# Spacing out the GpSimd queue's later row gathers with short scratch-buffer memsets

A Trainium2 kernel in raw Bass, reviewed for correctness before it was run.

## The reference

~~~python
import numpy as np
import jax
import jax.numpy as jnp
def _softmax(x, axis=-1):
    return jax.nn.softmax(x, axis=axis)
def _gelu(x):
    return jax.nn.gelu(x, approximate=True)
def _silu(x):
    return jax.nn.silu(x)
def _sigmoid(x):
    return jax.nn.sigmoid(x)
def _layernorm(x, axis=-1, eps=1e-05):
    m = jnp.mean(x, axis=axis, keepdims=True)
    v = jnp.var(x, axis=axis, keepdims=True)
    return (x - m) / jnp.sqrt(v + eps)
def _scatter_add(tgt, idx, src, axis=0):
    return tgt.at[idx].add(src)
def _segment_sum(src, seg, n):
    return jax.ops.segment_sum(src, seg, n)
kernel_name = 'mk_dlrm_tower_d1_rec_r8_4334e6'
def setup_inputs(seed: int=0):
    np.random.seed(seed)
    _w = jnp.asarray
    def _rec_inputs():
        import jax
        import jax.numpy as jnp
        _tk = jax.random.key(seed)
        dense_ctx = jax.random.normal(jax.random.fold_in(_tk, 190), (512, 16), jnp.float32)
        ids = jnp.stack([jax.random.randint(jax.random.fold_in(_tk, 200 + f), (512,), 0, v, jnp.int32) for f, v in enumerate([125000, 12500, 12500, 1250, 12500, 1000, 12500, 1250, 1250, 12500, 1000, 12500, 1000, 1250, 12500, 1250, 1250, 1250, 1250, 12500, 1250, 1250, 1250, 1000, 1000, 1000, 1250])], axis=1)
        tbl_0 = 0.05 * jax.random.normal(jax.random.fold_in(_tk, 500 + 0), (125000, 128), jnp.float32)
        tbl_1 = 0.05 * jax.random.normal(jax.random.fold_in(_tk, 500 + 1), (12500, 128), jnp.float32)
        tbl_2 = 0.05 * jax.random.normal(jax.random.fold_in(_tk, 500 + 2), (12500, 128), jnp.float32)
        tbl_3 = 0.05 * jax.random.normal(jax.random.fold_in(_tk, 500 + 3), (1250, 128), jnp.float32)
        tbl_4 = 0.05 * jax.random.normal(jax.random.fold_in(_tk, 500 + 4), (12500, 128), jnp.float32)
        tbl_5 = 0.05 * jax.random.normal(jax.random.fold_in(_tk, 500 + 5), (1000, 128), jnp.float32)
        tbl_6 = 0.05 * jax.random.normal(jax.random.fold_in(_tk, 500 + 6), (12500, 128), jnp.float32)
        tbl_7 = 0.05 * jax.random.normal(jax.random.fold_in(_tk, 500 + 7), (1250, 128), jnp.float32)
        tbl_8 = 0.05 * jax.random.normal(jax.random.fold_in(_tk, 500 + 8), (1250, 128), jnp.float32)
        tbl_9 = 0.05 * jax.random.normal(jax.random.fold_in(_tk, 500 + 9), (12500, 128), jnp.float32)
        tbl_10 = 0.05 * jax.random.normal(jax.random.fold_in(_tk, 500 + 10), (1000, 128), jnp.float32)
        tbl_11 = 0.05 * jax.random.normal(jax.random.fold_in(_tk, 500 + 11), (12500, 128), jnp.float32)
        tbl_12 = 0.05 * jax.random.normal(jax.random.fold_in(_tk, 500 + 12), (1000, 128), jnp.float32)
        tbl_13 = 0.05 * jax.random.normal(jax.random.fold_in(_tk, 500 + 13), (1250, 128), jnp.float32)
        tbl_14 = 0.05 * jax.random.normal(jax.random.fold_in(_tk, 500 + 14), (12500, 128), jnp.float32)
        tbl_15 = 0.05 * jax.random.normal(jax.random.fold_in(_tk, 500 + 15), (1250, 128), jnp.float32)
        tbl_16 = 0.05 * jax.random.normal(jax.random.fold_in(_tk, 500 + 16), (1250, 128), jnp.float32)
        tbl_17 = 0.05 * jax.random.normal(jax.random.fold_in(_tk, 500 + 17), (1250, 128), jnp.float32)
        tbl_18 = 0.05 * jax.random.normal(jax.random.fold_in(_tk, 500 + 18), (1250, 128), jnp.float32)
        tbl_19 = 0.05 * jax.random.normal(jax.random.fold_in(_tk, 500 + 19), (12500, 128), jnp.float32)
        tbl_20 = 0.05 * jax.random.normal(jax.random.fold_in(_tk, 500 + 20), (1250, 128), jnp.float32)
        tbl_21 = 0.05 * jax.random.normal(jax.random.fold_in(_tk, 500 + 21), (1250, 128), jnp.float32)
        tbl_22 = 0.05 * jax.random.normal(jax.random.fold_in(_tk, 500 + 22), (1250, 128), jnp.float32)
        tbl_23 = 0.05 * jax.random.normal(jax.random.fold_in(_tk, 500 + 23), (1000, 128), jnp.float32)
        tbl_24 = 0.05 * jax.random.normal(jax.random.fold_in(_tk, 500 + 24), (1000, 128), jnp.float32)
        tbl_25 = 0.05 * jax.random.normal(jax.random.fold_in(_tk, 500 + 25), (1000, 128), jnp.float32)
        tbl_26 = 0.05 * jax.random.normal(jax.random.fold_in(_tk, 500 + 26), (1250, 128), jnp.float32)
        _rk = jax.random.fold_in(_tk, 7)
        W_top1 = 0.0521996 * jax.random.normal(jax.random.fold_in(_tk, 801), (367, 512), jnp.float32)
        W_top2 = 0.0441942 * jax.random.normal(jax.random.fold_in(_tk, 802), (512, 256), jnp.float32)
        W_top3 = 0.0625 * jax.random.normal(jax.random.fold_in(_tk, 803), (256, 1), jnp.float32)
        b_top1 = jnp.zeros((512,), jnp.float32)
        b_top2 = jnp.zeros((256,), jnp.float32)
        return (dense_ctx, ids, tbl_0, tbl_1, tbl_2, tbl_3, tbl_4, tbl_5, tbl_6, tbl_7, tbl_8, tbl_9, tbl_10, tbl_11, tbl_12, tbl_13, tbl_14, tbl_15, tbl_16, tbl_17, tbl_18, tbl_19, tbl_20, tbl_21, tbl_22, tbl_23, tbl_24, tbl_25, tbl_26, W_top1, b_top1, W_top2, b_top2, W_top3)
    dense_ctx, ids, tbl_0, tbl_1, tbl_2, tbl_3, tbl_4, tbl_5, tbl_6, tbl_7, tbl_8, tbl_9, tbl_10, tbl_11, tbl_12, tbl_13, tbl_14, tbl_15, tbl_16, tbl_17, tbl_18, tbl_19, tbl_20, tbl_21, tbl_22, tbl_23, tbl_24, tbl_25, tbl_26, W_top1, b_top1, W_top2, b_top2, W_top3 = _rec_inputs()
    def _L0_rec_setup():
        import jax, jax.numpy as jnp
        import numpy as np
        NUM_FEATURES = 27
        EMBED_DIM = 128
        BATCH = 4096
        key = jax.random.key(seed)
        inputs = jax.random.normal(key, (BATCH, NUM_FEATURES, EMBED_DIM), dtype=jnp.float32)
        return {'inputs': inputs}
    _L0_rec_all = _L0_rec_setup()
    _L0_rec_in = {k: v for k, v in _L0_rec_all.items() if k in ()}
    del _L0_rec_all
    return {'dense_ctx': dense_ctx, 'ids': ids, 'tbl_0': tbl_0, 'tbl_1': tbl_1, 'tbl_2': tbl_2, 'tbl_3': tbl_3, 'tbl_4': tbl_4, 'tbl_5': tbl_5, 'tbl_6': tbl_6, 'tbl_7': tbl_7, 'tbl_8': tbl_8, 'tbl_9': tbl_9, 'tbl_10': tbl_10, 'tbl_11': tbl_11, 'tbl_12': tbl_12, 'tbl_13': tbl_13, 'tbl_14': tbl_14, 'tbl_15': tbl_15, 'tbl_16': tbl_16, 'tbl_17': tbl_17, 'tbl_18': tbl_18, 'tbl_19': tbl_19, 'tbl_20': tbl_20, 'tbl_21': tbl_21, 'tbl_22': tbl_22, 'tbl_23': tbl_23, 'tbl_24': tbl_24, 'tbl_25': tbl_25, 'tbl_26': tbl_26, 'W_top1': W_top1, 'b_top1': b_top1, 'W_top2': W_top2, 'b_top2': b_top2, 'W_top3': W_top3}
def reference(dense_ctx, ids, tbl_0, tbl_1, tbl_2, tbl_3, tbl_4, tbl_5, tbl_6, tbl_7, tbl_8, tbl_9, tbl_10, tbl_11, tbl_12, tbl_13, tbl_14, tbl_15, tbl_16, tbl_17, tbl_18, tbl_19, tbl_20, tbl_21, tbl_22, tbl_23, tbl_24, tbl_25, tbl_26, W_top1, b_top1, W_top2, b_top2, W_top3):
    import jax
    import jax.numpy as jnp
    def _L0_rec_ref(inputs):
        import jax, jax.numpy as jnp
        import numpy as np
        NUM_FEATURES = 27
        EMBED_DIM = 128
        BATCH = 4096
        interactions = jnp.einsum('bnd,bmd->bnm', inputs, inputs)
        n = inputs.shape[1]
        i, j = jnp.triu_indices(n, k=1)
        return interactions[:, i, j]
    e = jnp.stack([tbl_0[ids[:, 0]], tbl_1[ids[:, 1]], tbl_2[ids[:, 2]], tbl_3[ids[:, 3]], tbl_4[ids[:, 4]], tbl_5[ids[:, 5]], tbl_6[ids[:, 6]], tbl_7[ids[:, 7]], tbl_8[ids[:, 8]], tbl_9[ids[:, 9]], tbl_10[ids[:, 10]], tbl_11[ids[:, 11]], tbl_12[ids[:, 12]], tbl_13[ids[:, 13]], tbl_14[ids[:, 14]], tbl_15[ids[:, 15]], tbl_16[ids[:, 16]], tbl_17[ids[:, 17]], tbl_18[ids[:, 18]], tbl_19[ids[:, 19]], tbl_20[ids[:, 20]], tbl_21[ids[:, 21]], tbl_22[ids[:, 22]], tbl_23[ids[:, 23]], tbl_24[ids[:, 24]], tbl_25[ids[:, 25]], tbl_26[ids[:, 26]]], axis=1)
    z = _L0_rec_ref(e)
    z = z.reshape(z.shape[0], -1)
    h = jnp.concatenate([z, dense_ctx], axis=1)
    h = jnp.maximum(h @ W_top1 + b_top1, 0.0)
    h = jnp.maximum(h @ W_top2 + b_top2, 0.0)
    y = h @ W_top3
    return y
_drawn_inputs = setup_inputs
def setup_inputs(seed=0):
    import zlib
    import numpy as np
    out = dict(_drawn_inputs(seed))
    spreads = {'b_top1': (0.0, 0.1), 'b_top2': (0.0, 0.1)}
    factors = {}
    for name, (base, spread) in spreads.items():
        noise = np.random.default_rng([zlib.crc32(name.encode()), seed]).standard_normal(out[name].shape)
        drawn = base * np.exp(spread * noise) if base else spread * noise
        out[name] = jnp.asarray(drawn.astype(out[name].dtype))
    for name, factor in factors.items():
        out[name] = (out[name] * factor).astype(out[name].dtype)
    return out
~~~

## The kernel before

This version passed the check below.

~~~python
import concourse.bass as bass
from concourse import mybir
from contextlib import ExitStack
def dlrm_tower(nc, dense_rows, ids, picked_ids, gathered_tables, picked_tables,
               w1_chunks, b1_cols, w2, b2_cols, w3_cols, out):
    fp32 = mybir.dt.float32
    fp32r = mybir.dt.float32r
    i32 = mybir.dt.int32
    ALU = mybir.AluOpType
    ACT = mybir.ActivationFunctionType
    P = 128
    FG = len(gathered_tables)
    FP, B = picked_ids.shape
    F = FG + FP
    D = gathered_tables[0].shape[1]
    T = B // P
    S = 4
    G = P // S
    Q = 32
    QUADS = [list(range(f, min(f + 4, FG))) for f in range(0, FG, 4)]
    NQ = len(QUADS)
    GB = 4
    GU = 2 * GB
    U = G // GU
    J = F - 1
    W = (J - TAIL) // 2
    DN = dense_rows.shape[0]
    BLOCK_ROWS = [W * W, W * W, W * W, J * TAIL]
    ROWS = BLOCK_ROWS[:3] + [BLOCK_ROWS[3] + DN]
    NC = len(ROWS)
    N1 = w2.shape[0] // P
    N2 = w2.shape[1] // P
    ORDER = [0, 2, 1, 3]
    V = P
    CH = [t.shape[0] // V for t in picked_tables]
    CM = max(CH)
    WARM_UP = 10
    BY_ACT = [1 if CH[k] == min(CH) or k % 2 else 2 for k in range(FP)]
    TABLES = 3
    RING = 10
    LAG = 2
    DURING_PICKS = FP - LAG
    ctx = ExitStack()
    with ctx:
        def sb(name, shape, dt=fp32):
            return ctx.enter_context(nc.sbuf_tensor(name, shape, dt))
        def pb(name, shape, dt=fp32):
            return ctx.enter_context(nc.psum_tensor(name, shape, dt))
        def sem(name):
            return ctx.enter_context(nc.semaphore(name))
        ids_sb = sb("ids_sb", [P, T, FG], i32)
        pick_ids = sb("pick_ids", [V, TABLES, B], i32)
        row_int = sb("row_int", [V, 2, CM], i32)
        row_no = sb("row_no", [V, 2, CM])
        table = sb("table", [V, TABLES, CM, D])
        parts = sb("parts", [V, 2, 2, CM, D], fp32r)
        hot = sb("hot", [V, 2, CM, B], fp32r)
        ident = sb("ident", [P, P])
        rows = sb("rows", [P, RING, 4, D])
        ET = sb("ET", [P, T, G, S, Q])
        gram = sb("gram", [P, 2, J, G])
        zT = sb("zT", [P, T, NC, P])
        w1_sb = sb("w1_sb", [P, NC, N1 * P])
        w2_sb = sb("w2_sb", [P, N1, N2 * P])
        w3_sb = sb("w3_sb", [P, N2])
        b1_sb = sb("b1_sb", [P, N1])
        b2_sb = sb("b2_sb", [P, N2])
        h1 = sb("h1", [P, N1, P])
        h2 = sb("h2", [P, N2, P])
        y_sb = sb("y_sb", [1, B])
        psT = pb("psT", [P, 2, 4, P])
        psG = pb("psG", [P, 2, 2, 512])
        psH = pb("psH", [P, 2, 4, P])
        def h1_psum(t, n):
            return psG[:, n // 2, n % 2, 0:P] if t == T - 1 else psH[:, n // 2, n % 2, :]
        def h2_psum(t, n):
            return psH[:, n, 2, :] if t == T - 1 else psH[:, 0, 2 + n, :]
        def y_psum(t):
            return psH[0:1, 0 if t == T - 1 else 1, 3, :]
        psP = psG[:, :, 0, :]
        blocks = nc.dram_tensor("pair_blocks", (T, 2, P, W * G), fp32, kind="Internal").ap()
        tail = nc.dram_tensor("pair_tail", (T, P, TAIL * G), fp32, kind="Internal").ap()
        ids_in = sem("ids_in")
        ident_zero = sem("ident_zero")
        ident_ready = sem("ident_ready")
        pad_zero = sem("pad_zero")
        gram_zero = sem("gram_zero")
        w1_in = sem("w1_in")
        w2_in = sem("w2_in")
        small_in = sem("small_in")
        dense_in = sem("dense_in")
        gathered = [[sem(f"gathered_{t}_{q}") for q in range(NQ)] for t in range(T)]
        pick_ids_in = [sem(f"pick_ids_in_{k}") for k in range(FP)]
        row_int_ready = sem("row_int_ready")
        row_no_ready = sem("row_no_ready")
        table_in = [sem(f"table_in_{k}") for k in range(FP)]
        distance_ready = sem("distance_ready")
        last_hot_ready = sem("last_hot_ready")
        hot_ready = sem("hot_ready")
        high_ready = sem("high_ready")
        first_half_ready = sem("first_half_ready")
        low_ready = sem("low_ready")
        filled = sem("filled")
        picked = sem("picked")
        picked_out = sem("picked_out")
        et_dve = sem("et_dve")
        et_act = sem("et_act")
        multiplied = sem("multiplied")
        gram_dve = sem("gram_dve")
        gram_act = sem("gram_act")
        blocks_out = [[sem(f"blocks_out_{t}_{b}") for b in range(2)] for t in range(T)]
        tail_out = [sem(f"tail_out_{t}") for t in range(T)]
        chunk_in = [[sem(f"chunk_in_{t}_{c}") for c in range(NC)] for t in range(T)]
        l1_done = sem("l1_done")
        l2_done = sem("l2_done")
        l3_done = sem("l3_done")
        h1_dve = sem("h1_dve")
        h1_act = sem("h1_act")
        h2_dve = sem("h2_dve")
        h2_act = sem("h2_act")
        y_ready = sem("y_ready")
        out_done = sem("out_done")
        def row_number(k, c):
            return row_no[:, int(CH[k] != min(CH)), c:c + 1]
        BY_DVE = [n < DURING_PICKS or n % 2 == 0 for n in range(T * NQ)]
        def wait_copied(eng, n):
            if sum(BY_DVE[:n]):
                eng.wait_ge(et_dve, sum(BY_DVE[:n]))
            if n - sum(BY_DVE[:n]):
                eng.wait_ge(et_act, n - sum(BY_DVE[:n]))
        def quad_views(n):
            fs = QUADS[n % NQ]
            return (ET[:, n // NQ, :, :, fs[0]:fs[-1] + 1],
                    psT[:, n % 2, 0:len(fs), :].rearrange("d f (s g) -> d g s f", s=S))
        def unit_views(m, s, banks):
            t, u = divmod(m, U)
            src = psG[Q * s:Q * s + J, m % 2, banks, 0:GB * S * J].rearrange(
                "i b (g c) -> i b g c", c=S * J)[:, :, :, J * s:J * (s + 1)]
            dst = gram[Q * s:Q * s + J, t % 2, :, GU * u:GU * (u + 1)].rearrange("i j (b g) -> i b g j", g=GB)
            return dst[:, banks], src
        UNIT_BANKS = [[slice(0, 2)]] * (T * U - 1) + [[slice(0, 1), slice(1, 2)]]
        def units(t):
            return [("unit", U * t + u) for u in range(U)]
        def quads(a, b):
            return [("quad", n) for n in range(a, b)]
        def mlp(t):
            return [("layer1", t), ("layer2", t), ("layer2_end", t)]
        steps = units(0) + quads(DURING_PICKS, DURING_PICKS + 1) + units(1) + quads(DURING_PICKS + 1, 3 * NQ) + mlp(0)
        steps += quads(3 * NQ, 3 * NQ + 1) + units(2) + [("layer3", 0)] + quads(3 * NQ + 1, 3 * NQ + 2) + mlp(1)
        steps += quads(3 * NQ + 2, 4 * NQ) + [("layer3", 1)] + units(3)
        steps += mlp(2) + [("chunk", 0), ("chunk", 1), ("layer3", T - 2), ("chunk", 2), ("chunk", 3),
                           ("relu1", T - 1), ("layer2", T - 1), ("layer3", T - 1)]
        block = ctx.enter_context(nc.Block())
        @block.sync
        def _(sp):
            sp.dma_start(ids_sb[:, :, :], ids).then_inc(ids_in, 16)
            for k in range(FP):
                if k >= TABLES:
                    sp.wait_ge(hot_ready, sum(CH[:k - TABLES + 1]) - sum(BY_ACT[:k - TABLES + 1]))
                    sp.wait_ge(last_hot_ready, sum(BY_ACT[:k - TABLES + 1]))
                if k >= 1:
                    sp.dma_start(pick_ids[:, k % TABLES, :], picked_ids[k].partition_broadcast(V)
                                 ).then_inc(pick_ids_in[k], 16)
                if k >= TABLES:
                    sp.wait_ge(low_ready, k - TABLES + 1)
                sp.dma_start(table[:, k % TABLES, 0:CH[k], :],
                             picked_tables[k].rearrange("(p c) d -> p c d", c=CH[k])).then_inc(table_in[k], 16)
            sp.dma_start(w1_sb[:, :, :], w1_chunks).then_inc(w1_in, 16)
            sp.dma_start(zT[BLOCK_ROWS[3]:ROWS[3], :, 3, :],
                         dense_rows.rearrange("k (t p) -> k t p", p=P)).then_inc(dense_in, 16)
            sp.dma_start(w2_sb[:, :, :], w2.rearrange("(k p) n -> p k n", p=P)).then_inc(w2_in, 16)
            sp.dma_start(b1_sb[:, :], b1_cols).then_inc(small_in, 16)
            sp.dma_start(b2_sb[:, :], b2_cols).then_inc(small_in, 16)
            sp.dma_start(w3_sb[:, :], w3_cols).then_inc(small_in, 16)
            def read_rows(t, c, block, i0, ni, w):
                src = block.rearrange("(s i) (j g) -> s i j g", s=S, g=G)[:, i0:i0 + ni, :, :].rearrange(
                    "s i j g -> (i j) s g")
                sp.dma_start(zT[0:ni * w, t, c, :].rearrange("r (s g) -> r s g", s=S), src
                             ).then_inc(chunk_in[t][c], 16)
            for t in range(T):
                sp.wait_ge(gram_dve, U * (t + 1))
                sp.wait_ge(gram_act, U * (t + 1))
                for b in range(2):
                    sp.dma_start(blocks[t, b], gram[:, t % 2, W * b:W * (b + 1), :].rearrange("p j g -> p (j g)")
                                 ).then_inc(blocks_out[t][b], 16)
                sp.dma_start(tail[t], gram[:, t % 2, 2 * W:J, :].rearrange("p j g -> p (j g)")
                             ).then_inc(tail_out[t], 16)
                sp.wait_ge(blocks_out[t][0], 16)
                read_rows(t, 0, blocks[t, 0], 0, W, W)
                sp.wait_ge(blocks_out[t][1], 16)
                read_rows(t, 1, blocks[t, 1], 0, W, W)
                read_rows(t, 2, blocks[t, 1], W, W, W)
                sp.wait_ge(tail_out[t], 16)
                read_rows(t, 3, tail[t], 0, J, TAIL)
            sp.wait_ge(y_ready, T)
            sp.dma_start(out.rearrange("b o -> o b"), y_sb[:, :]).then_inc(out_done, 16)
            sp.wait_ge(out_done, 16)
        @block.gpsimd
        def _(pool):
            pool.memset(ident[:, :], 0.0).then_inc(ident_zero, 1)
            pool.wait_ge(ident_zero, 1)
            pool.affine_select(out=ident[:, :], in_=ident[:, :], compare_op=ALU.not_equal, fill=1.0, base=0,
                               pattern=[[-1, P]], channel_multiplier=1).then_inc(ident_ready, 1)
            for x, chunks in enumerate((min(CH), max(CH))):
                pool.iota(row_int[:, x, :], pattern=[[1, CM]], base=0, channel_multiplier=chunks
                          ).then_inc(row_int_ready, 1)
            pool.wait_ge(ids_in, 16)
            for n in range(T * NQ):
                t, q = divmod(n, NQ)
                if n >= RING:
                    pool.wait_ge(filled, n - RING + 1)
                for x, f in enumerate(QUADS[q]):
                    pool.indirect_dma_start(
                        out=rows[:, n % RING, x, :], out_offset=None, in_=gathered_tables[f],
                        in_offset=bass.IndirectOffsetOnAxis(ap=ids_sb[:, t, f:f + 1], axis=0),
                    ).then_inc(gathered[t][q], 16)
        @block.tensor
        def _(pe):
            def transposes(n):
                t, q = divmod(n, NQ)
                pe.wait_ge(gathered[t][q], 16 * len(QUADS[q]))
                if n >= 2:
                    wait_copied(pe, n - 1)
                for x, f in enumerate(QUADS[q]):
                    last = pe.transpose(psT[:, n % 2, x, :], rows[:, n % RING, x, :], ident[:, :])
                last.then_inc(filled, 1)
            def pick(k):
                if k >= 2:
                    pe.wait_ge(picked_out, k - 1)
                for x, ready in enumerate((high_ready, low_ready)):
                    if k == 0 and x == 0:
                        pe.wait_ge(first_half_ready, 1)
                    else:
                        pe.wait_ge(ready, k + 1)
                    for c in range(CH[k]):
                        if k == 0 and x == 0 and c == CH[k] // 2:
                            pe.wait_ge(high_ready, 1)
                        if x == 0:
                            own = CH[k] - BY_ACT[k]
                            if c < own:
                                pe.wait_ge(hot_ready, sum(CH[:k]) - sum(BY_ACT[:k]) + c + 1)
                            else:
                                pe.wait_ge(last_hot_ready, sum(BY_ACT[:k]) + c - own + 1)
                        last = pe.matmul(psP[:, k % 2, :], parts[:, k % 2, x, c, :], hot[:, k % 2, c, :],
                                         start=x == 0 and c == 0, stop=x == 1 and c == CH[k] - 1)
                last.then_inc(picked, 1)
            def product_unit(m):
                t, u = divmod(m, U)
                if u == 0:
                    wait_copied(pe, NQ * (t + 1))
                if m == 0:
                    pe.wait_ge(picked_out, FP)
                if m >= 2:
                    pe.wait_ge(gram_dve, m - 1)
                    pe.wait_ge(gram_act, m - 1)
                for x in range(GU):
                    group = ET[:, t, GU * u + x, :, :]
                    stationary = group.rearrange("d s f -> d (s f)")[:, 0:Q * (S - 1) + J]
                    o = psG[0:Q * (S - 1) + J, m % 2, x // GB, S * J * (x % GB):S * J * (x % GB + 1)]
                    last = pe.matmul(o, stationary, group[:, :, 1:F], start=True, stop=True)
                    if x + 1 in [GB * banks.stop for banks in UNIT_BANKS[m]]:
                        last.then_inc(multiplied, 1)
            def layer1(t):
                for c in range(NC):
                    pe.wait_ge(chunk_in[t][c], 16)
                if t == 0:
                    pe.wait_ge(w1_in, 16)
                    pe.wait_ge(dense_in, 16)
                else:
                    pe.wait_ge(y_ready, t)
                for n in range(N1):
                    for c in range(NC):
                        last = pe.matmul(psH[:, n // 2, n % 2, :], w1_sb[0:ROWS[c], c, P * n:P * (n + 1)],
                                         zT[0:ROWS[c], t, c, :], start=c == 0, stop=c == NC - 1)
                    if n % 2 == 1:
                        last.then_inc(l1_done, 1)
            def last_layer1(c):
                if c == 0:
                    pe.wait_ge(gram_dve, U * T)
                    pe.wait_ge(gram_act, U * T)
                pe.wait_ge(chunk_in[T - 1][c], 16)
                for n in ORDER:
                    last = pe.matmul(psG[:, n // 2, n % 2, 0:P], w1_sb[0:ROWS[c], c, P * n:P * (n + 1)],
                                     zT[0:ROWS[c], T - 1, c, :], start=c == 0, stop=c == NC - 1)
                    if c == NC - 1:
                        last.then_inc(l1_done, 1)
            def layer2(t, outputs):
                if t == 0:
                    pe.wait_ge(w2_in, 16)
                if t < T - 1:
                    pe.wait_ge(h1_dve, 2 * (t + 1))
                if t < T - 1:
                    order = [(k, n) for n in outputs for k in range(N1)]
                else:
                    order = [(k, n) for n in outputs for k in ORDER]
                first, end = order[0][0], order[-1][0]
                for k, n in order:
                    pe.wait_ge(h1_dve if k < 2 else h1_act, 2 * t + 1 + k % 2)
                    last = pe.matmul(h2_psum(t, n), w2_sb[:, k, P * n:P * (n + 1)], h1[:, k, :],
                                     start=k == first, stop=k == end)
                    if k == end:
                        last.then_inc(l2_done, 1)
            def layer3(t):
                if t == 0:
                    pe.wait_ge(small_in, 48)
                for k in range(N2):
                    if k == 1 and t == T - 1:
                        pe.wait_ge(h2_act, 1)
                    else:
                        pe.wait_ge(h2_dve, N2 * t + k + 1)
                    last = pe.matmul(y_psum(t), w3_sb[:, k:k + 1], h2[:, k, :], start=k == 0, stop=k == N2 - 1)
                last.then_inc(l3_done, 1)
            pe.wait_ge(ident_ready, 1)
            for x in range(WARM_UP):
                pe.matmul(psH[:, 0, 0, :], ident[:, :], ident[:, :], start=True, stop=True)
            for x in range(FP):
                pick(x)
                if x >= LAG:
                    transposes(x - LAG)
            pe.wait_ge(pad_zero, T)
            for step, x in steps:
                if step == "unit":
                    product_unit(x)
                elif step == "quad":
                    transposes(x)
                elif step == "layer1":
                    layer1(x)
                elif step == "layer2":
                    layer2(x, range(1 if x < T - 1 else N2))
                elif step == "layer2_end":
                    layer2(x, range(1, N2))
                elif step == "layer3":
                    layer3(x)
                elif step == "chunk":
                    last_layer1(x)
        @block.vector
        def _(dve):
            def quad_copy(n):
                if BY_DVE[n]:
                    dve.wait_ge(filled, n + 1)
                    dve.tensor_copy(*quad_views(n)).then_inc(et_dve, 1)
            def make_hot(k):
                dve.wait_ge(pick_ids_in[k], 16)
                if k >= 2:
                    dve.wait_ge(picked, k - 1)
                for c in range(CH[k] - BY_ACT[k]):
                    dve.tensor_scalar(hot[:, k % 2, c, :], pick_ids[:, k % TABLES, :], row_number(k, c), None, ALU.is_equal
                                      ).then_inc(hot_ready, 1)
            def split_low(k):
                dve.wait_ge(high_ready, k + 1)
                dve.tensor_tensor(parts[:, k % 2, 1, 0:CH[k], :], table[:, k % TABLES, 0:CH[k], :],
                                  parts[:, k % 2, 0, 0:CH[k], :], ALU.subtract).then_inc(low_ready, 1)
            def unit_copies(m):
                if m // U >= 2:
                    dve.wait_ge(blocks_out[m // U - 2][0], 16)
                    dve.wait_ge(blocks_out[m // U - 2][1], 16)
                    dve.wait_ge(tail_out[m // U - 2], 16)
                for x, banks in enumerate(UNIT_BANKS[m]):
                    dve.wait_ge(multiplied, m + x + 1)
                    dve.tensor_copy(*unit_views(m, 0, banks))
                    last = dve.tensor_copy(*unit_views(m, 1, banks))
                last.then_inc(gram_dve, 1)
            def relu1(t):
                for n in range(2):
                    dve.wait_ge(l1_done, 2 * t + 1 + (2 * n if t == T - 1 else 0))
                    dve.tensor_scalar(h1[:, n, :], h1_psum(t, n), b1_sb[:, n:n + 1], 0.0, ALU.add, ALU.max
                                      ).then_inc(h1_dve, 1)
            def relu2(t):
                if t < T - 1:
                    dve.wait_ge(l2_done, N2 * (t + 1))
                else:
                    dve.wait_ge(l2_done, N2 * t + 1)
                for n in range(N2 if t < T - 1 else 1):
                    dve.tensor_scalar(h2[:, n, :], h2_psum(t, n), b2_sb[:, n:n + 1], 0.0, ALU.add, ALU.max
                                      ).then_inc(h2_dve, 1)
            def take_y(t):
                dve.wait_ge(l3_done, t + 1)
                dve.tensor_copy(y_sb[:, P * t:P * (t + 1)], y_psum(t)).then_inc(y_ready, 1)
            dve.memset(gram[:, :, :, :].rearrange("p b j g -> p (b j g)"), 0.0).then_inc(gram_zero, 1)
            dve.wait_ge(row_no_ready, 1)
            for k in range(FP):
                make_hot(k)
                split_low(k)
                if k >= 1 + LAG:
                    quad_copy(k - 1 - LAG)
            quad_copy(DURING_PICKS - 1)
            dve.wait_ge(small_in, 48)
            for step, x in steps:
                if step == "unit":
                    unit_copies(x)
                elif step == "quad":
                    quad_copy(x)
                elif step in ("layer1", "relu1"):
                    relu1(x)
                elif step == "layer2_end" or step == "layer2" and x == T - 1:
                    relu2(x)
                elif step == "layer3":
                    take_y(x)
        @block.scalar
        def _(act):
            def quad_copy(n):
                if not BY_DVE[n]:
                    act.wait_ge(filled, n + 1)
                    act.copy(*quad_views(n)).then_inc(et_act, 1)
            def pick_copy(k):
                act.wait_ge(picked, k + 1)
                act.copy(ET[:, :, :, :, FG + k], psP[:, k % 2, :].rearrange("d (t s g) -> d t g s", t=T, s=S)
                         ).then_inc(picked_out, 1)
            def split_high(k):
                act.wait_ge(table_in[k], 16)
                if k >= 2:
                    act.wait_ge(picked, k - 1)
                half = CH[k] // 2
                if k == 0:
                    act.copy(parts[:, k % 2, 0, 0:half, :], table[:, k % TABLES, 0:half, :]).then_inc(first_half_ready, 1)
                    act.copy(parts[:, k % 2, 0, half:CH[k], :], table[:, k % TABLES, half:CH[k], :]).then_inc(high_ready, 1)
                else:
                    act.copy(parts[:, k % 2, 0, 0:CH[k], :], table[:, k % TABLES, 0:CH[k], :]).then_inc(high_ready, 1)
            def make_last_hot(k):
                act.wait_ge(pick_ids_in[k], 16)
                chunks = range(CH[k] - BY_ACT[k], CH[k])
                for c in chunks:
                    act.activation(hot[:, k % 2, c, :], pick_ids[:, k % TABLES, :], ACT.Abs, bias=row_number(k, c),
                                   scale=-1.0).then_inc(distance_ready, 1)
                for x, c in enumerate(chunks):
                    act.wait_ge(distance_ready, sum(BY_ACT[:k]) + x + 1)
                    act.activation(hot[:, k % 2, c, :], hot[:, k % 2, c, :], ACT.Relu, bias=1.0, scale=-1.0
                                   ).then_inc(last_hot_ready, 1)
            def zero_pads(t):
                act.wait_ge(gram_zero, 1)
                act.copy(ET[:, t, :, :, F:Q].rearrange("d g s f -> d (g s) f"),
                         gram[:, 0, 0:S * (Q - F), :].rearrange("d f g -> d (f g)").rearrange(
                             "d (x f) -> d x f", f=Q - F)).then_inc(pad_zero, 1)
            def unit_copies(m):
                if m // U >= 2:
                    act.wait_ge(blocks_out[m // U - 2][0], 16)
                    act.wait_ge(blocks_out[m // U - 2][1], 16)
                    act.wait_ge(tail_out[m // U - 2], 16)
                for x, banks in enumerate(UNIT_BANKS[m]):
                    act.wait_ge(multiplied, m + x + 1)
                    act.copy(*unit_views(m, 2, banks))
                    last = act.copy(*unit_views(m, 3, banks))
                last.then_inc(gram_act, 1)
            def relu1(t):
                for n in range(2, 4):
                    act.wait_ge(l1_done, 2 * t + 2 + (2 * (n - 2) if t == T - 1 else 0))
                    act.activation(h1[:, n, :], h1_psum(t, n), ACT.Relu, bias=b1_sb[:, n:n + 1]).then_inc(h1_act, 1)
            def last_relu2():
                act.wait_ge(l2_done, N2 * T)
                act.activation(h2[:, 1, :], h2_psum(T - 1, 1), ACT.Relu, bias=b2_sb[:, 1:2]).then_inc(h2_act, 1)
            act.dma_start(pick_ids[:, 0, :], picked_ids[0].partition_broadcast(V)).then_inc(pick_ids_in[0], 16)
            act.wait_ge(row_int_ready, 2)
            act.copy(row_no[:, :, :], row_int[:, :, :]).then_inc(row_no_ready, 1)
            act.wait_ge(row_no_ready, 1)
            split_high(0)
            make_last_hot(0)
            for x in range(FP):
                if x + 1 < FP:
                    split_high(x + 1)
                    make_last_hot(x + 1)
                pick_copy(x)
                if x >= LAG:
                    quad_copy(x - LAG)
                if x < T:
                    zero_pads(x)
            act.wait_ge(small_in, 48)
            act.wait_ge(gram_zero, 1)
            for step, x in steps:
                if step == "unit":
                    unit_copies(x)
                elif step == "quad":
                    quad_copy(x)
                elif step in ("layer1", "relu1"):
                    relu1(x)
                elif step == "layer2" and x == T - 1:
                    last_relu2()
def feature_order(sizes, picked):
    by_size = sorted(range(len(sizes)), key=lambda f: (-sizes[f], f))
    gather, pick = by_size[:-picked], by_size[-picked:]
    return gather, pick[::-1]
def chunk_rows(features, n_dense):
    n = len(features)
    w = (n - 1 - TAIL) // 2
    def pair(i, j):
        a, b = sorted((features[i], features[j]))
        return a * n - a * (a + 1) // 2 + b - a - 1 if i < j else -1
    chunks = [[pair(i, j) for i in range(w) for j in range(1, w + 1)],
              [pair(i, j) for i in range(w) for j in range(w + 1, 2 * w + 1)],
              [pair(i, j) for i in range(w, 2 * w) for j in range(w + 1, 2 * w + 1)],
              [pair(i, j) for i in range(n - 1) for j in range(n - TAIL, n)]]
    chunks[3] += [n * (n - 1) // 2 + x for x in range(n_dense)]
    return [c + [-1] * (128 - len(c)) for c in chunks]
PICKED = 12
TAIL = 4
def kernel(**inputs):
    import numpy as np
    import concourse.bacc as bacc
    from concourse.bass_utils import run_bass_kernel_spmd
    def columns(v):
        return np.ascontiguousarray(np.asarray(v).reshape(-1, 128).T)
    ids = np.asarray(inputs["ids"])
    n_dense = inputs["dense_ctx"].shape[1]
    gather, pick = feature_order([inputs[f"tbl_{f}"].shape[0] for f in range(ids.shape[1])], PICKED)
    w1 = np.asarray(inputs["W_top1"])
    w1_chunks = np.zeros((128, 4, w1.shape[1]), w1.dtype)
    for c, chunk in enumerate(chunk_rows(gather + pick, n_dense)):
        for p, row in enumerate(chunk):
            if row >= 0:
                w1_chunks[p, c] = w1[row]
    arrays = {
        "in_dense": np.ascontiguousarray(np.asarray(inputs["dense_ctx"]).T),
        "in_ids": np.ascontiguousarray(ids[:, gather].reshape(-1, 128, len(gather)).transpose(1, 0, 2)),
        "in_picked_ids": np.ascontiguousarray(ids[:, pick].T),
        "in_w1": w1_chunks,
        "in_b1": columns(inputs["b_top1"]),
        "in_w2": np.ascontiguousarray(inputs["W_top2"]),
        "in_b2": columns(inputs["b_top2"]),
        "in_w3": columns(inputs["W_top3"]),
    }
    for f in gather + pick:
        table = np.asarray(inputs[f"tbl_{f}"])
        if f in pick:
            table = np.concatenate([table, np.zeros((-len(table) % 128, table.shape[1]), table.dtype)])
        arrays[f"in_tbl_{f}"] = np.ascontiguousarray(table)
    nc = bacc.Bacc("TRN2", target_bir_lowering=False, num_devices=1)
    aps = {name: nc.dram_tensor(name, a.shape, mybir.dt.from_np(a.dtype), kind="ExternalInput").ap()
           for name, a in arrays.items()}
    out = nc.dram_tensor("out_y", (ids.shape[0], 1), mybir.dt.float32, kind="ExternalOutput").ap()
    dlrm_tower(nc, aps["in_dense"], aps["in_ids"], aps["in_picked_ids"],
               [aps[f"in_tbl_{f}"] for f in gather], [aps[f"in_tbl_{f}"] for f in pick],
               aps["in_w1"], aps["in_b1"], aps["in_w2"], aps["in_b2"], aps["in_w3"], out)
    r = run_bass_kernel_spmd(nc, [arrays], core_ids=[0])
    return r.results[0]["out_y"]
~~~

## The change

The GpSimd queue issues 60 indirect row gathers, and the later ones compete with other DMA traffic on the same 16 engines. From the ninth quad on, the change puts a short memset of a private 256-column scratch tile after each gather, so that the gathers leave the queue at a slower pace. Each memset waits for the previous one through a new semaphore, so the scratch tile is never written twice at once. Results are meant to stay the same; only the issue timing of the gathers moves.

~~~diff
--- before.py
+++ after.py
@@ -39,8 +39,9 @@
     TABLES = 3
     RING = 10
     LAG = 2
     DURING_PICKS = FP - LAG
+    PAUSE = 256
     ctx = ExitStack()
     with ctx:
         def sb(name, shape, dt=fp32):
             return ctx.enter_context(nc.sbuf_tensor(name, shape, dt))
@@ -55,8 +56,9 @@
         table = sb("table", [V, TABLES, CM, D])
         parts = sb("parts", [V, 2, 2, CM, D], fp32r)
         hot = sb("hot", [V, 2, CM, B], fp32r)
         ident = sb("ident", [P, P])
+        pause = sb("pause", [P, PAUSE])
         rows = sb("rows", [P, RING, 4, D])
         ET = sb("ET", [P, T, G, S, Q])
         gram = sb("gram", [P, 2, J, G])
         zT = sb("zT", [P, T, NC, P])
@@ -80,8 +82,9 @@
         psP = psG[:, :, 0, :]
         blocks = nc.dram_tensor("pair_blocks", (T, 2, P, W * G), fp32, kind="Internal").ap()
         tail = nc.dram_tensor("pair_tail", (T, P, TAIL * G), fp32, kind="Internal").ap()
         ids_in = sem("ids_in")
+        paused = sem("paused")
         ident_zero = sem("ident_zero")
         ident_ready = sem("ident_ready")
         pad_zero = sem("pad_zero")
         gram_zero = sem("gram_zero")
@@ -204,8 +207,9 @@
             for x, chunks in enumerate((min(CH), max(CH))):
                 pool.iota(row_int[:, x, :], pattern=[[1, CM]], base=0, channel_multiplier=chunks
                           ).then_inc(row_int_ready, 1)
             pool.wait_ge(ids_in, 16)
+            pauses = 0
             for n in range(T * NQ):
                 t, q = divmod(n, NQ)
                 if n >= RING:
                     pool.wait_ge(filled, n - RING + 1)
@@ -213,8 +217,13 @@
                     pool.indirect_dma_start(
                         out=rows[:, n % RING, x, :], out_offset=None, in_=gathered_tables[f],
                         in_offset=bass.IndirectOffsetOnAxis(ap=ids_sb[:, t, f:f + 1], axis=0),
                     ).then_inc(gathered[t][q], 16)
+                    if n >= DURING_PICKS - 2:
+                        if pauses:
+                            pool.wait_ge(paused, pauses)
+                        pool.memset(pause[:, :], 0.0).then_inc(paused, 1)
+                        pauses += 1
         @block.tensor
         def _(pe):
             def transposes(n):
                 t, q = divmod(n, NQ)
~~~

## The check

The check is the build for the chip, then a run in the instruction-level simulator with its race detector on. The run must end, and the outputs must be finite and agree with the reference within bounds. The ways it can end:

A. it passes
B. a data race: two accesses to the same memory (SBUF, PSUM or DRAM) that nothing orders, a PSUM bank conflict among them
C. a semaphore race: a wait that different increments can meet, or an increment or clear that is not ordered with a wait and can change what the wait sees
D. deadlock or hang: instructions wait on each other for ever, whether the build finds the cycle, the simulator stops, or the run times out
E. NaN or inf turns up in an output or on the way
F. wrong values: finite, but they differ from the reference by more than the check allows
G. a read of memory that was never written or still holds another tile's data, or an access out of bounds
H. the build refuses the kernel: no space, an operand or instruction that the hardware rules do not allow, or a check of the builder such as low-precision accumulation
I. the chip stops the program with an error

## The review, before the run

With 27 features and `PICKED = 12`, FG is 15, T is 4 and NQ is 4, with quads of 4, 4, 4 and 3 features. `DURING_PICKS` is 12 − 2 = 10, so the guard `n >= DURING_PICKS - 2` holds for n = 8 to 15. These are all quads of the last two batch tiles, which gives 2 × 15 = 30 memsets.

**Scratch tile `pause`.** Only `pool.memset(pause[:, :], 0.0)` writes it and nothing reads it. Two successive writes come from one engine. From the second memset on, `pool.wait_ge(paused, pauses)` stands in front. `pauses` is incremented after each memset is issued, so memset k+1 waits for exactly k completions. That closes the write-after-write even if same-engine order alone does not count. No NaN can escape from the tile, because no instruction reads it.

**Semaphore `paused`.** It has one producer and one waiter, both on the GpSimd queue. When the wait asks for value k, exactly k increments have been issued and all are needed, so no different set of increments can meet it. The values go 1, 2, …, 29 and the semaphore ends at 30. The thirtieth increment has no wait behind it. It can matter only at the close of the block, and that memset is issued long before `sp.wait_ge(out_done, 16)` can pass, because the last tile's pair products, layers and store come after it. This unawaited last memset deserves the least trust, but nothing later touches its bytes or its semaphore.

**Deadlock.** The new wait depends only on memsets already issued on the same queue, and these depend on nothing else. The existing `pool.wait_ge(filled, n - RING + 1)` is unchanged. For n = 15 it needs `filled` at 6, that is, quads 0 to 5 transposed, and PE does those inside the pick loop. Those transposes need gathers 0 to 5, which are issued before the first pause. Later quads arrive later, but no engine that Pool waits for needs a gather that Pool has not yet issued.

**Ring reuse in `rows`.** Slot `n % RING` is rewritten only after `filled` reaches n − 9. Gathers into one slot go to separate x columns. PE waits for `16 * len(QUADS[q])`, so all three or four DMAs must complete. The memset adds no increment to `gathered`.

**SBUF space.** Bytes per partition in the larger tensors:
- `ET` 65,536; `hot` 40,960; `parts` 20,480; `rows` 20,480; `table` 15,360.
- `zT` and `w1_sb` 8,192 each; `gram` 6,656; `pick_ids` 6,144; `w2_sb` 4,096.
- `h1` and `y_sb` 2,048 each; `h2` 1,024; `ident` 512; about 430 in small tensors.

The old total is about 202,160. The new `[P, PAUSE]` fp32 tile adds 1,024, for about 203,184. The Trainium skill's page "SBUF — State Buffer" gives about 208 KiB usable on trn2, so about 9.6 KB remain. Tensors declared after `pause` move by 1,024 bytes, which preserves alignment.

**Semaphore budget.** The kernel has 102 before and 103 after, against the 256 that the skill's overview states.

**Operand rules.** The memset is fp32 to SBUF on GpSimd, the same form as the existing `pool.memset(ident[:, :], 0.0)`. It touches no PSUM.

**Port sharing with VectorE.** A GpSimd instruction and a two-port VectorE copy can block each other for the length of an instruction. That costs time and does not change data.

**Timing shift on the other engines.** PSUM hand-offs rest on semaphores, not on pace. `psT` reuse waits through `wait_copied(pe, n - 1)`. `psG` units wait on `gram_dve` and `gram_act`. `psH` is guarded by `h1_dve`, `h1_act`, `l2_done` and `y_ready`. For example, the last `layer2` writes both `psH` banks only after `h1_dve` reaches 7, and VectorE makes that increment after `take_y(2)`. Delaying quads 8 to 15 does not remove any of these edges.

**Python scope.** `pauses` is a local of the GpSimd function; `pause`, `paused` and `DURING_PICKS` are closure names defined earlier. No existing name is shadowed.

**Numerics.** No arithmetic, index or layout feeding the output changes.

Chances: A 94%, B 1.5%, C 1.5%, D 1%, E 0.2%, F 0.5%, G 0.3%, H 0.8%, I 0.2%.

Forecast: A.

## The result

The version passed the check. It also gave the right result on a Trainium2 chip.

## An earlier try

An earlier version of this change failed with a data race:

~~~text
RaceCondition: Single-core race (core 0)
WRITE(pause) without proper synchronization with prior op WRITE(pause) which is Pool instruction #41, but this WRITE is only synchronized with Pool instructions through #5.
Prior Instruction I-263 :  PL Memset out=[dt.float32@pause_set:[[256, 128], [1, 256]]] mode=Const constant=0 
Current Instruction I-267 :  PL Memset out=[dt.float32@pause_set:[[256, 128], [1, 256]]] mode=Const constant=0 
~~~

From that version to this one:

~~~diff
--- before.py
+++ after.py
@@ -83,6 +83,7 @@
         blocks = nc.dram_tensor("pair_blocks", (T, 2, P, W * G), fp32, kind="Internal").ap()
         tail = nc.dram_tensor("pair_tail", (T, P, TAIL * G), fp32, kind="Internal").ap()
         ids_in = sem("ids_in")
+        paused = sem("paused")
         ident_zero = sem("ident_zero")
         ident_ready = sem("ident_ready")
         pad_zero = sem("pad_zero")
@@ -207,6 +208,7 @@
                 pool.iota(row_int[:, x, :], pattern=[[1, CM]], base=0, channel_multiplier=chunks
                           ).then_inc(row_int_ready, 1)
             pool.wait_ge(ids_in, 16)
+            pauses = 0
             for n in range(T * NQ):
                 t, q = divmod(n, NQ)
                 if n >= RING:
@@ -217,7 +219,10 @@
                         in_offset=bass.IndirectOffsetOnAxis(ap=ids_sb[:, t, f:f + 1], axis=0),
                     ).then_inc(gathered[t][q], 16)
                     if n >= DURING_PICKS - 2:
-                        pool.memset(pause[:, :], 0.0)
+                        if pauses:
+                            pool.wait_ge(paused, pauses)
+                        pool.memset(pause[:, :], 0.0).then_inc(paused, 1)
+                        pauses += 1
         @block.tensor
         def _(pe):
             def transposes(n):
~~~

## Which parts matter

Each of these was run through the same check:

- the change without its part at lines 217 to 217 (from `@block.tensor`) of the kernel before: passed the check

## Why

The pauses touch only memory that nothing else uses. Their one hazard is against themselves, and a wait closes it.

**The scratch tile.** `pool.memset(pause[:, :], 0.0)` runs 30 times: quads 8 to 15 cover two batch tiles of 4 + 4 + 4 + 3 gathers. All 30 write the same 256 columns on 128 partitions. The order comes from these lines:

`if pauses:`
`    pool.wait_ge(paused, pauses)`
`pool.memset(pause[:, :], 0.0).then_inc(paused, 1)`
`pauses += 1`

The first memset finds `pauses` at 0 and waits for nothing. The second waits for 1, the third for 2, and the last for 29. Each wait therefore needs every earlier memset to have completed.

The earlier try decides that this wait is needed for the check. There the line was a bare `pool.memset(pause[:, :], 0.0)` with no increment and no wait. The check reported `WRITE(pause) without proper synchronization with prior op WRITE(pause)`, with both instructions on Pool. Program order on one queue did not count as an order between the two writes, although both wrote zeros that nothing reads. Nothing but the semaphore, the counter, the wait and the increment separates that failure from this pass.

**The count.** Small slips here would break it, none of them run. With `pauses += 1` above an unconditional wait, the first memset would wait for its own increment and Pool would stop for ever. A wait for `pauses - 1` would leave each memset after the first unordered with the one just before it, which is the reported race again. A second producer on `paused` could let a wait pass with the wrong increment.

**The rest of the Pool queue.** Each new wait needs only memsets issued earlier on the same queue, so it adds no cycle with another engine. The gathers keep their guard `pool.wait_ge(filled, n - RING + 1)`, and the memset adds nothing to `gathered[t][q]`. PE's `pe.wait_ge(gathered[t][q], 16 * len(QUADS[q]))` therefore still counts only gathers. Had the memset incremented `gathered`, DMA and compute increments would have mixed in one count (not run).

**Space and semaphores.** The tile adds 1,024 bytes per partition to about 202,160, and `paused` brings the semaphores to 103. The run without the inserted memset block also passed. It shows that the tile, the semaphore and the counter fit, and that the results do not depend on the pauses.

**Later timing.** Gathers that leave later can shift the transposes of quads 8 to 15. The hand-offs through `psT`, `psG`, `psH` and `rows` use semaphores whose lines did not change.

The evidence does not settle whether the pauses make the kernel faster, since no timing is shown. It also does not show whether the bare memsets would do any harm on a chip.

## On a chip

This version gave the right result on a Trainium2 chip, so its values are not left open; its speed is, because no timing is shown. Whether the earlier try's unordered writes could misbehave there was not run: by the Trainium skill's "GPSIMD Engine Reference" each Q7 core keeps its own 16 partitions and starts its share of the next instruction after finishing the last, and by the code both writes are zeros that nothing reads.

## The review in hindsight

The forecast was right. The deciding step was the trace of the counter: "memset k+1 waits for exactly k completions. That closes the write-after-write even if same-engine order alone does not count." The earlier try bears out the second half, because without the wait the check rejected two Pool writes to `pause` in program order.

The second useful step was to see that `paused` has one producer and one waiter on the same queue, and that each wait asks for every increment issued so far. That rules out both a wait on `paused` met by the wrong increments and a new cycle with another engine through it.

One small weakness is the ranking. The review named the unawaited last memset as the place deserving the least trust. That memset has no later access to conflict with, as the review itself went on to say. The place where a missing line does fail the check is each consecutive pair of memsets, which the review had rightly closed in its first paragraph on the tile. The code held a hint: `pool.wait_ge(ident_zero, 1)` already orders a Pool memset against the next Pool instruction on the same tile.

## What to carry to other kernels

When a change adds filler instructions that write a scratch tile again and again, check each write against the one before it, even on one engine and even if nothing reads the tile. The race detector here did not accept Pool program order as an order between two writes. With one tile and one producer, count the wait trip by trip: it must ask for exactly the increments already issued, and the first trip must not wait for its own.
